# A change to a kernel

A Trainium2 kernel in raw Bass. Each change is traced through the code before it is run; then its result is given, and at the end why.

## The inputs

From the reference program:

~~~python
kernel_name = 'mk_sandwich_d1_jaxref_r4_687e42'
~~~

The reference program's inputs, by name, type and shape:

~~~text
L0_attn_x: float32 [8, 512, 256]
L0_attn_W_in: float32 [1088, 256]
L0_attn_dw_weight: float32 [512, 4]
L0_attn_dw_bias: float32 [512]
L0_attn_W_bc: float32 [4096, 512]
L0_attn_W_out: float32 [256, 512]
L0_attn_skip: float32 [512]
L0_attn_A_log: float32 [32, 32]
L0_attn_dt_bias: float32 [32]
L0_ffn_W1: float32 [1024, 256]
L0_ffn_b1: float32 [1024]
L0_ffn_W2: float32 [256, 1024]
L0_ffn_b2: float32 [256]
~~~

## The kernel

This version passes the check below. Parts that the changes do not touch are left out, as marked.

~~~python
from contextlib import ExitStack
import concourse.bass as bass
from concourse import mybir
F32 = mybir.dt.float32
ALU = mybir.AluOpType
ACT = mybir.ActivationFunctionType
AX = mybir.AxisListType
P = 128
B, T, D = 8, 512, 256
TT = T // P
KD = D // P
DI = 512
KI = DI // P
H, N, DH = 32, 32, 16
HP = P // N
HG = H // HP
NJ = 4
TAPS = 4
FF = 1024
KF = FF // P
C = 64
NC = T // C
PAIRS = NC // 2
# ... lines 24 to 29 left out
    def __init__(self, ctx, nc, name, per, step=1, credited=True):
        self.sem, self.per, self.step = ctx.enter_context(nc.semaphore(name)), per, step
        self.given = per if credited else 0
    def at(self, b, item):
        return (b * self.per + self.given + item + 1) * self.step
class Own:
    def __init__(self, sem):
        self.sem, self.n = sem, 0
    def one(self):
        self.n += 1
        return 1
# ... lines 41 to 44 left out
def project(nc, a, dram):
    with ExitStack() as ctx:
        def sb(name, shape):
            return ctx.enter_context(nc.sbuf_tensor(name, shape, F32))
        def sem(name):
            return ctx.enter_context(nc.semaphore(name))
        ident = sb("p_ident", [P, P])
        w_in = sb("w_in", [P, KD, 2 * DI + 2 * H])
# ... lines 53 to 77 left out
        ps_x = [ctx.enter_context(nc.psum_tensor(f"ps_x{k}", [P, T], F32)) for k in range(KD)]
        BANKS = 3
        ps_w = [ctx.enter_context(nc.psum_tensor(f"ps_w{k}", [P, T], F32)) for k in range(BANKS)]
        ps_l = ctx.enter_context(nc.psum_tensor("ps_l", [P, T], F32))
        ps_u = [ctx.enter_context(nc.psum_tensor(f"ps_u{k}", [P, T], F32)) for k in range(2)]
        def sig(name, per, step=1, credited=True):
            return Signal(ctx, nc, "p_" + name, per, step, credited)
# ... lines 85 to 114 left out
        with nc.Block() as block:
# ... lines 116 to 131 left out
                    sp.dma_start(dram["valT"][b], val.ap()).then_inc(val_stored.sem, val_stored.step)
# ... lines 133 to 151 left out
            def _(pe):
# ... lines 153 to 155 left out
                def transpose_xn(b):
                    pe.wait_ge(xn_ready.sem, xn_ready.at(b, TT - 1))
                    pe.wait_ge(xnT_ready.sem, xnT_ready.at(b, -1))
                    for k in range(KD):
                        for t in range(TT):
                            mm = pe.transpose(ps_x[k][:, t * P:(t + 1) * P], xn[:, t, k * P:(k + 1) * P], ident.ap())
                    mm.then_inc(xT_made.sem, xT_made.step)
                def tile(b, i):
# ... lines 164 to 170 left out
                    for k in range(KD):
                        mm = pe.matmul(ps_w[i % BANKS].ap(), w_in[:, k, col:col + P], xnT[:, k, :],
                                       start=(k == 0), stop=(k == KD - 1))
                    mm.then_inc(tile_made.sem, tile_made.step)
                def body(b, last):
                    pe.wait_ge(xnT_ready.sem, xnT_ready.at(b, KD - 1))
                    pe.wait_ge(logit_ready.sem, logit_ready.at(b, -1))
                    for k in range(KD):
                        mm = pe.matmul(ps_l[0:2 * H, :], w_in[:, k, 2 * DI:2 * DI + 2 * H], xnT[:, k, :],
# ... lines 180 to 186 left out
                    for t in range(TT):
                        pe.wait_ge(val_ready.sem, val_ready.at(b, KI - 1))
                        pe.wait_ge(u_ready.sem, u_ready.at(b, t - 2))
                        for k in range(KI):
                            mm = pe.transpose(ps_u[t % 2][:, k * P:(k + 1) * P], val[:, k, t * P:(t + 1) * P], ident.ap())
# ... lines 192 to 244 left out
            def _(dve):
# ... lines 246 to 254 left out
                def layernorm(b):
# ... lines 256 to 260 left out
                    for t in range(TT):
                        ins = dve.bn_aggr(mv[:, t, :], stats[:, t, :])
# ... lines 263 to 270 left out
                def convolve(b, taps_):
                    for k in taps_:
                        for i in range(KI):
# ... lines 274 to 279 left out
                            else:
                                ins = dve.scalar_tensor_tensor(out=conv[:, i, :], in0=src, scalar=taps[:, i, k:k + 1],
# ... lines 282 to 344 left out
def mix(nc, a, dram):
    LAST = HG - 1
    HALF = HG // 2
    SEG = NJ * HP * T // P
    STEPS = C // HALF
    with ExitStack() as ctx:
        def sb(name, shape):
            return ctx.enter_context(nc.sbuf_tensor("m_" + name, shape, F32))
        def ps(name):
            return ctx.enter_context(nc.psum_tensor("m_ps_" + name, [P, T], F32))
        def sem(name):
            return ctx.enter_context(nc.semaphore("m_" + name))
        def sig(name, per, step=1, credited=True):
            return Signal(ctx, nc, "m_" + name, per, step, credited)
        ident = sb("ident", [P, P])
        head_sum = sb("head_sum", [P, N])
        causal = sb("causal", [P, C])
        carry = sb("carry", [P, NC, C])
        A = sb("A", [P, HG])
        nA = sb("nA", [P, HG])
        one = sb("one", [P, 1])
        psi = sb("psi", [P, 2, 2, HG, NC, C + 1])
        shear = sb("shear", [P, 2, HG, T])
        prod = sb("prod", [P, 2, 2, HALF * NC])
        e_end = sb("e_end", [P, 2, HG, NC])
        w_bc = sb("w_bc", [P, NJ, KI, P])
        valT = sb("valT", [P, KI, T])
        u = sb("u", [P, 2, TT, HP * DH])
        raw = [sb(f"raw{s}", [P, NJ, T]) for s in range(2)]
        sq = sb("sq", [P, 2, T])
        scale = sb("scale", [P, NJ, T])
        rows_ = sb("rows", [P, T])
        compact = sb("compact", [P, SEG])
        factor = sb("factor", [P, SEG])
        k = [sb(f"k{s}", [P, 2, T]) for s in range(2)]
        q = [sb(f"q{s}", [P, 2, T]) for s in range(2)]
        det = [sb(f"det{s}", [P, T]) for s in range(2)]
# ... lines 382 to 387 stand in the diff
        end = sb("end", [P, 2, NC])
        coef = sb("coef", [P, 2, 2, NC])
        y = sb("y", [P, T])
        ps_a = [ps(f"a{n}") for n in range(2)]
        ps_s = ps("s")
        ps_g = ctx.enter_context(nc.psum_tensor("m_ps_g", [P, HP, T], F32))
        ps_y = ps("y")
        def ps_dX(c):
            col = PAIRS * C + c // 2 * 2 * DH
            return ps_g[:, 2 + c % 2, col:col + 2 * DH].rearrange("p (r d) -> p r d", r=2)
        consts_in = sem("consts_in")
        const_set = sem("const_set")
        w_in = [sig(f"w_in{j}", HG, 16) for j in range(NJ)]
        val_in = [sig(f"val_in{kt}", 1, 16) for kt in range(KI)]
        val_used = [sig(f"val_used{kt}", 1) for kt in range(KI - 1)]
        u_in = [sig(f"u_in{s}", HG // 2, 16) for s in range(2)]
        n_alpha_in = [sig(f"n_alpha_in{n}", HP, 16) for n in range(2)]
        beta_in = [sig(f"beta_in{n}", HP, 16) for n in range(HG)]
        e_end_in = sig("e_end_in", HP, 16)
        factor_in = sig("factor_in", 3 * HG, 16)
        beta_scaled = sig("beta_scaled", HG)
        stepped = sig("stepped", 2)
        gd_in = [sig(f"gd_in{s}", HG // 2 * HP, 16) for s in range(2)]
        log_ready = sig("log_ready", HG)
        sum_ready = sig("sum_ready", HG)
        det_ready = sig("det_ready", HG)
        a_made = sig("a_made", HG * NJ)
        raw_ready = sig("raw_ready", HG * NJ)
        sq_ready = sig("sq_ready", HG * NJ)
        sums_made = sig("sums_made", HG * NJ)
        norm_ready = sig("norm_ready", HG)
        rows_ready = sig("rows_ready", HG)
        compact_in = sig("compact_in", HG * NJ, 16)
        rows_stored = sig("rows_stored", HG, 16)
        scale_in = sig("scale_in", HG * HP, 16)
        scaled = sig("scaled", HG)
        raw_used = sig("raw_used", HG)
        k_ready = sig("k_ready", HG)
        q_ready = sig("q_ready", HG)
        g_made = sig("g_made", HG)
        g_ready = sig("g_ready", HG * 2)
# ... lines 429 to 434 stand in the diff
        X_ready = sig("X_ready", HG * (NC - 1))
        y_made = sig("y_made", HG)
        y_ready = sig("y_ready", HG)
        y_stored = sig("y_stored", HG * HP, 16)
        steps_dve, own_dve = sem("steps_dve"), sem("own_dve")
        def chunks(v):
            return v.rearrange("p (c t) -> p c t", c=NC)
        def by_chunk(v):
            return v.ap().rearrange("p r (c t) -> p r c t", c=NC)
        def over_rows_of(v):
            return chunks(v).unsqueeze(1).to_broadcast([P, 2, NC, C])
        def spread(src, parts=N):
            return src.unsqueeze(0).to_broadcast([parts, *src.shape])
        with nc.Block() as block:
            @block.sync
            def _(sp):
                for dst, name in ((ident, "ident"), (head_sum, "head_sum"), (A, "a_log")):
                    sp.dma_start(dst.ap(), a[name]).then_inc(consts_in, 16)
                for odd in range(2):
                    half = slice(odd * C, (odd + 1) * C)
                    sp.dma_start(causal[half, :], a["causal"][half, half]).then_inc(consts_in, 16)
                for s in (*w_in, *val_in, *u_in, *n_alpha_in, *beta_in, *gd_in, e_end_in, factor_in, compact_in, rows_stored,
                          scale_in):
                    sp.sem_inc(s.sem, s.given * s.step)
                def heads(name, b, h, groups):
                    return dram[name][b].rearrange("(g h) t -> h g t", h=HP)[h, groups]
                def load_u(b, group):
                    heads_of_group = slice(group * HP * DH, (group + 1) * HP * DH)
                    sp.dma_start(u[:, group % 2], dram["u"][b][:, :, heads_of_group]
                                 ).then_inc(u_in[group % 2].sem, u_in[group % 2].step)
                def load_val(b, kt):
                    sp.dma_start(valT[:, kt, :], dram["valT"][b][:, kt, :]).then_inc(val_in[kt].sem, val_in[kt].step)
                def load_n_alpha(b, half):
                    groups = slice(half * HALF, (half + 1) * HALF)
                    for h in range(HP):
                        sp.dma_start(shear[h * N:(h + 1) * N, 1, groups, :],
                                     spread(heads("n_alpha", b, h, groups))).then_inc(n_alpha_in[half].sem, n_alpha_in[half].step)
                def load_beta(b, group):
                    for h in range(HP):
                        sp.dma_start(shear[h * N:(h + 1) * N, 0, group, :],
                                                           spread(dram["beta"][b, group * HP + h])).then_inc(beta_in[group].sem, beta_in[group].step)
                def load_e_end(b):
                    for h in range(HP):
                        sp.dma_start(e_end[h * N:(h + 1) * N, 0, :, :], spread(heads("e_end", b, h, slice(0, HG)))).then_inc(e_end_in.sem, e_end_in.step)
# ... lines 479 to 522 left out
                def body(b, last):
                    for group in range(HG):
                        ahead = not (last and group == LAST)
                        if not last:
# ... lines 527 to 530 left out
                            if group == LAST - 1:
                                for kt in range(KI):
                                    if kt < KI - 1:
                                        sp.wait_ge(val_used[kt].sem, val_used[kt].at(b, 0))
                                    else:
                                        sp.wait_ge(a_made.sem, a_made.at(b, HG * NJ - 1))
                                    load_val(b + 1, kt)
                        if ahead:
# ... lines 539 to 541 left out
                            load_u(*((b, group + 1) if group < LAST else (b + 1, 0)))
                        if not (last and group >= LAST - 1):
                            two_on = (b, group + 2) if group < LAST - 1 else (b + 1, group + 2 - HG)
                            load_factor(*two_on)
                            sp.wait_ge(coef_ready.sem, coef_ready.at(b, group))
                            load_gd(*two_on)
                    if not last:
                        load_e_end(b + 1)
                over_rows(sp, body)
            @block.tensor
            def _(pe):
                for s in (a_made, *val_used, sums_made, g_made, kT_made, dX_made, y_made, even_outputs):
# ... lines 554 to 573 stand in the diff
                    pe.matmul(ps_s[j * N:(j + 1) * N, :], head_sum.ap(), sq[:, j % 2, :],
# ... lines 575 to 598 stand in the diff
                    pe.wait_ge(g_ready.sem, g_ready.at(b, group * 2 - 1))
                    for part in range(2):
                        for pair in range(PAIRS):
# ... lines 602 to 615 stand in the diff
                            mm = pe.matmul(ps_y[h * N:h * N + DH, c * C:(c + 1) * C],
                                           u[rows_of(c), s, c // 2, h * DH:(h + 1) * DH],
# ... lines 618 to 623 stand in the diff
                    pe.wait_ge(y_ready.sem, y_ready.at(b, group - 1))
# ... lines 625 to 665 stand in the diff
                own_a = sem("own_act")
                act.activation(A.ap(), A.ap(), ACT.Exp).then_inc(own_a, 1)
                act.wait_ge(own_a, 1)
                act.activation(nA.ap(), A.ap(), ACT.Copy, scale=-1.0).then_inc(own_a, 1)
                act.wait_ge(own_a, 2)
                def scale_beta(b, group):
                    act.wait_ge(beta_in[group].sem, beta_in[group].at(b, HP - 1))
                    act.activation(shear[:, 0, group, :], shear[:, 0, group, :], ACT.Copy,
                                                  scale=A[:, group:group + 1]).then_inc(beta_scaled.sem, beta_scaled.step)
                def evacuate(b, group, j, loads=True):
                    s = group % 2
                    if j == 0:
                        act.wait_ge(raw_used.sem, raw_used.at(b, group - 2))
                    act.wait_ge(a_made.sem, a_made.at(b, group * NJ + j))
                    act.wait_ge(sums_made.sem, sums_made.at(b, group * NJ + j - 2))
                    act.activation(sq[:, j % 2, :], ps_a[j % 2].ap(), ACT.Square).then_inc(sq_ready.sem, sq_ready.step)
                    act.activation(raw[s][:, j, :], ps_a[j % 2].ap(), ACT.Copy).then_inc(raw_ready.sem, raw_ready.step)
                    if loads:
                        act.dma_start(w_bc[:, j, :, :].rearrange("p k m -> p (k m)"),
                                      a["w_bcT"][(group + 1) % HG, j]).then_inc(w_in[j].sem, w_in[j].step)
                def norms(b, group):
                    act.wait_ge(sums_made.sem, sums_made.at(b, group * NJ + NJ - 1))
                    act.wait_ge(compact_in.sem, compact_in.at(b, group * NJ - 1))
                    act.activation(rows_.ap(), ps_s.ap(), ACT.Sqrt).then_inc(norm_ready.sem, norm_ready.step)
                def copy_kT(b, group):
                    for part in range(2):
# ... lines 692 to 697 stand in the diff
                    act.activation(y.ap(), ps_y.ap(), ACT.Copy).then_inc(y_ready.sem, y_ready.step)
                    act.wait_ge(y_ready.sem, y_ready.at(b, group))
                    for h in range(HP):
                        act.dma_start(dram["yT"][b, group, h * DH:(h + 1) * DH, :],
                                      y[h * N:h * N + DH, :]).then_inc(y_stored.sem, y_stored.step)
                def det_log(b, group):
                    s = group % 2
                    act.wait_ge(gd_in[s].sem, gd_in[s].at(b, (group // 2 + 1) * HP - 1))
                    act.activation(det[s].ap(), det[s].ap(), ACT.Ln, bias=one[:, :],
                                   scale=nA[:, group % HG:group % HG + 1]).then_inc(log_ready.sem, log_ready.step)
                def det_inverse(b, group):
                    act.wait_ge(sum_ready.sem, sum_ready.at(b, group))
                    act.activation(det[group % 2].ap(), det[group % 2].ap(), ACT.Exp,
                                   scale=-1.0).then_inc(det_ready.sem, det_ready.step)
                for group in range(HALF):
                    scale_beta(0, group)
                for j in range(NJ):
                    evacuate(0, 0, j)
                norms(0, 0)
                for group in range(HALF, HG):
                    scale_beta(0, group)
                det_log(0, 0)
                det_inverse(0, 0)
                for j in range(NJ):
# ... lines 722 to 752 stand in the diff
            def _(dve):
                for s in (stepped, sum_ready, rows_ready, scaled, raw_used, k_ready, q_ready, g_ready,
                          coef_ready, X_ready):
                    dve.sem_inc(s.sem, s.given * s.step)
                dve.memset(one.ap(), 1.0).then_inc(const_set, 1)
                dve.memset(e_end.ap(), 1.0).then_inc(const_set, 1)
                dve.memset(factor.ap(), 1.0).then_inc(const_set, 1)
                dve.memset(ps_y.ap(), 0.0).then_inc(const_set, 1)
# ... lines 761 to 771 left out
                psi_t = [psi.ap().rearrange("p r k g c t -> p r k (g c) t")[:, :, :, n * HALF * NC:(n + 1) * HALF * NC, :]
                         for n in range(2)]
                shear_t = [shear.ap().rearrange("p k g (c t) -> p k (g c) t", c=NC)[:, :, n * HALF * NC:(n + 1) * HALF * NC, :]
                           for n in range(2)]
                def start_psi(b, half):
                    dve.wait_ge(n_alpha_in[half].sem, n_alpha_in[half].at(b, HP - 1))
                    dve.wait_ge(beta_scaled.sem, beta_scaled.at(b, half * HALF + HALF - 1))
# ... lines 779 to 781 left out
                def step_psi(b, half, first, last):
                    for i in range(first, last):
# ... lines 784 to 786 left out
                        if i % 2 == 0:
                            dve.tensor_tensor(prod.ap(), psi_t[half][:, :, :, :, t],
                                              shear_t[half][:, :, :, t].unsqueeze(1).to_broadcast([P, 2, 2, HALF * NC]),
                                              ALU.mult).then_inc(steps.sem, steps.one())
                        else:
                            ins = dve.tensor_tensor(psi_t[half][:, :, :, :, t + 1], psi_t[half][:, :, :, :, t],
                                                    prod[:, :, ::-1, :], ALU.add)
                            ins.then_inc(steps.sem, steps.one()) if t < C - 1 else ins.then_inc(stepped.sem, stepped.step)
                def step_rows(b, half, t):
# ... lines 796 to 801 left out
                    for row in range(2):
                        dve.wait_ge(steps.sem, before + 1 + row)
                        ins = dve.tensor_tensor(psi_t[half][:, row, :, :, t + 1], psi_t[half][:, row, :, :, t],
# ... lines 805 to 835 left out
                def body(b, last):
                    for group in range(HG):
# ... lines 838 to 841 left out
                        if last and half == 0:
                            done = end_at
                        def advance(n):
                            nonlocal done
                            n = min(n, end_at - done)
                            if n and done == 0:
                                start_psi(psi_b, half)
                            step_psi(psi_b, half, done, done + n)
                            done += n
                        dve.wait_ge(scale_in.sem, scale_in.at(b, (group + 1) * HP - 1))
                        dve.wait_ge(raw_ready.sem, raw_ready.at(b, group * NJ + 1))
                        dve.tensor_tensor(r4[:, 0:2, :], r4[:, 0:2, :], scale[:, 0:2, :], ALU.mult).then_inc(own.sem, own.one())
                        b_scaled = own.n
                        advance(1)
                        dve.wait_ge(raw_ready.sem, raw_ready.at(b, group * NJ + 3))
                        dve.tensor_tensor(r4[:, 2:4, :], r4[:, 2:4, :], scale[:, 2:4, :], ALU.mult).then_inc(scaled.sem, scaled.step)
                        advance(1)
                        dve.wait_ge(own.sem, b_scaled)
                        dve.wait_ge(kT_made.sem, kT_made.at(b, 2 * (group - 2) + 1))
                        dve.wait_ge(g_made.sem, g_made.at(b, group - 2))
                        dve.wait_ge(y_made.sem, y_made.at(b, group - 2))
                        dve.tensor_tensor(by_chunk(k[s]), over_rows_of(r4[:, 0, :]),
                                          psi[:, :, 0, group, :, 0:C], ALU.mult).then_inc(own.sem, own.one())
                        kz_made = own.n
                        advance(1)
                        dve.tensor_tensor(by_chunk(kt), over_rows_of(r4[:, 1, :]),
                                          psi[:, :, 1, group, :, 1:], ALU.mult).then_inc(own.sem, own.one())
                        kx_made = own.n
                        advance(1)
                        dve.wait_ge(scaled.sem, scaled.at(b, group))
                        dve.wait_ge(det_ready.sem, det_ready.at(b, group))
# ... lines 873 to 879 stand in the diff
                        dve.wait_ge(own.sem, c_scaled)
                        dve.wait_ge(k_ready.sem, k_ready.at(b, group))
                        dve.tensor_tensor(by_chunk(kt), over_rows_of(r4[:, 2, :]),
                                          psi[:, :, 1, group, :, 1:], ALU.mult).then_inc(own.sem, own.one())
                        advance(1)
                        dve.tensor_tensor(by_chunk(q[s])[:, ::-1], over_rows_of(r4[:, 3, :]),
                                          psi[:, :, 0, group, :, 1:], ALU.mult).then_inc(raw_used.sem, raw_used.step)
                        cz_made = own.n
                        advance(1)
                        dve.wait_ge(own.sem, cz_made)
                        dve.wait_ge(raw_used.sem, raw_used.at(b, group))
# ... lines 891 to 897 stand in the diff
                                          ALU.mult).then_inc(own.sem, own.one())
                        end_made = own.n
                        advance(1)
                        dve.wait_ge(own.sem, end_made)
                        dve.tensor_tensor(coef.ap(), psi[:, ::-1, ::-1, group, :, C].rearrange("p r k c -> p k r c"),
                                          end.ap().unsqueeze(2).to_broadcast([P, 2, 2, NC]),
                                          ALU.mult).then_inc(coef_ready.sem, coef_ready.step)
                        advance(1)
# ... lines 906 to 929 stand in the diff
                            advance(1)
                            dve.wait_ge(own.sem, cross_made)
                            flat = cross.ap().rearrange("p o i d -> p (o i) d")
# ... lines 933 to 938 stand in the diff
                    clear_counts()
                over_rows(dve, body)
def ffn(nc, a, dram, out):
    F32R = mybir.dt.float32r
    with ExitStack() as ctx:
        def sb(name, shape, dt=F32):
            return ctx.enter_context(nc.sbuf_tensor("f_" + name, shape, dt))
        def sem(name):
            return ctx.enter_context(nc.semaphore("f_" + name))
        def sig(name, per, step=1, credited=True):
            return Signal(ctx, nc, "f_" + name, per, step, credited)
# ... lines 950 to 983 left out
        ps_o = [ctx.enter_context(nc.psum_tensor(f"f_ps_o{k}", [P, 2, D], F32)) for k in range(2)]
        ps_x = [ctx.enter_context(nc.psum_tensor(f"f_ps_x{k}", [P, T], F32)) for k in range(KD)]
        ps_h = [ctx.enter_context(nc.psum_tensor(f"f_ps_h{k}", [P, T], F32)) for k in range(2)]
        ps_2 = [ctx.enter_context(nc.psum_tensor(f"f_ps_2{k}", [P, 2, D], F32)) for k in range(2)]
# ... lines 988 to 1008 left out
        g_ready = sig("g_ready", KF)
# ... lines 1010 to 1024 left out
        with nc.Block() as block:
# ... lines 1026 to 1070 left out
            def _(pe):
# ... lines 1072 to 1074 left out
                def project_out(b, s, t):
# ... lines 1076 to 1078 left out
                    for k in range(KI):
                        mm = pe.matmul(ps_o[t // 2][:, t % 2, :], y[s][:, k, t * P:(t + 1) * P], w_out[:, k, :],
# ... lines 1081 to 1083 left out
                def transpose_xn(b):
                    pe.wait_ge(xn_ready.sem, xn_ready.at(b, 0))
                    pe.wait_ge(xl_ready.sem, xl_ready.at(b, -1))
                    for k in range(KD):
                        for t in range(TT):
                            mm = pe.transpose(ps_x[k][:, t * P:(t + 1) * P], xn[:, t, k * P:(k + 1) * P], ident.ap())
# ... lines 1090 to 1099 left out
                def body(b, s, i, left):
                    pe.wait_ge(xl_ready.sem, xl_ready.at(b, KD - 1))
                    for f in range(KF):
                        pe.wait_ge(g_ready.sem, g_ready.at(b, f - 2))
                        for k in range(KD):
                            for part in (xh, xl):
                                mm = pe.matmul(ps_h[f % 2].ap(), t1[:, k, f * P:(f + 1) * P], part[:, k, :],
# ... lines 1107 to 1115 left out
                    for t in range(TT):
                        for f in range(KF):
                            for part in (gh, gl):
                                mm = pe.matmul(ps_2[t // 2][:, t % 2, :], part[:, f, t * P:(t + 1) * P], t2[:, f, :],
                                               start=(f == 0 and part is gh), stop=(f == KF - 1 and part is gl),
                                               skip_group_check=True)
# ... lines 1122 to 1175 left out
            def _(dve):
# ... lines 1177 to 1181 left out
                def moments(src, n, signal):
# ... lines 1183 to 1185 left out
                    for t in range(TT):
                        ins = dve.bn_aggr(mv[n][:, t, :], stats[:, t, :])
                        ins.then_inc(own.sem, own.one()) if t < TT - 1 else ins.then_inc(signal.sem, signal.step)
                def normalise(dst, src, n, count=None):
                    for t in range(TT):
                        ins = dve.tensor_scalar(dst[:, t, :], src(t), mv[n][:, t, 0:1], rstd[n][:, t:t + 1],
# ... lines 1192 to 1245 left out
                def body(b, s, i, left):
# ... lines 1247 to 1259 left out
                    for half_ in range(2):
                        ins = dve.tensor_tensor(o2[:, 2 * half_:2 * half_ + 2, :], ps_2[half_].ap(),
# ... lines 1262 to 1291 left out
def kernel(L0_attn_x, L0_attn_W_in, L0_attn_dw_weight, L0_attn_dw_bias, L0_attn_W_bc, L0_attn_W_out, L0_attn_skip,
# ... lines 1293 to 1299 left out
    w_in = np.asarray(L0_attn_W_in)
    steps = w_in[2 * DI:].reshape(H, 2, D)
    w_bc = np.asarray(L0_attn_W_bc).reshape(HG, HP, NJ, N, KI, P)
# ... lines 1303 to 1326 left out
~~~

## The check

Each version is built for the chip and then run in the instruction-level simulator with its race detector on. The run must end, and the outputs must be finite and agree with the reference within bounds. A version can fail by a data race, a semaphore race, a deadlock, NaN or inf, wrong values, a read of memory that it has not written, or a refusal by the build. The simulator fills memory that was never written with NaN and refuses most reads of bytes that still belong to an earlier tile. The race detector takes semaphore waits and drains, with what follows from them, as order. Queue order serves between TensorE's matmuls and transposes, except in the row-tile case below; on another engine it does not order a compute instruction's write after an earlier compute instruction's read, whatever the distance. It also counts as data races, when nothing orders them, two engines on one PSUM bank and 32-partition quadrant, reads included; two matmuls from different row tiles of one tiling mode into one bank and quadrant; and two Pool instructions in which different Q7 cores both read or both write the same 16 partitions, the cores being counted from each operand's start partition. A wait on an engine's compute instruction covers its earlier compute instructions. Most reads of SBUF or PSUM bytes last written under another tensor's name are refused, padding included.

## Change 1, to the kernel above

~~~diff
--- before.py
+++ after.py
@@ -382,6 +382,7 @@
         kt = sb("kt", [P, 2, T])
         g = sb("g", [P, HP, PAIRS * C])
         kT = sb("kT", [P, 2, T])
+        dX = sb("dX", [P, NC - 1, 2, DH])
         X = sb("X", [P, NC - 1, 2, DH])
         cross = sb("cross", [P, 2, 2, DH])
         V = sb("V", [P, 2, DH])
@@ -429,6 +430,7 @@
         kT_made = sig("kT_made", HG * 2)
         kT_ready = sig("kT_ready", HG * 2)
         dX_made = sig("dX_made", HG)
+        dX_ready = sig("dX_ready", HG)
         passed, sp_passed = sem("passed"), sem("sp_passed")
         even_outputs = sig("even_outputs", HG)
         coef_ready = sig("coef_ready", HG)
@@ -554,20 +556,19 @@
                     pe.sem_inc(s.sem, s.given * s.step)
                 pe.wait_ge(consts_in, 80)
                 pe.wait_ge(const_set, 5)
-                def products(b, group, js):
-                    for j in js:
-                        pe.wait_ge(w_in[j].sem, w_in[j].at(b, group))
-                        pe.wait_ge(raw_ready.sem, raw_ready.at(b, group * NJ + j - 2))
-                        for kt in range(KI):
-                            if group % HG == 0 and j == 0:
-                                pe.wait_ge(val_in[kt].sem, val_in[kt].at(b, group // HG))
-                            mm = pe.matmul(ps_a[j % 2].ap(), w_bc[:, j, kt, :], valT[:, kt, :],
-                                           start=(kt == 0), stop=(kt == KI - 1))
-                            if group % HG == LAST and j == NJ - 1 and kt < KI - 1:
-                                mm.then_inc(val_used[kt].sem, val_used[kt].step)
-                        mm.then_inc(a_made.sem, a_made.step)
-                        if j:
-                            sum_squares(b, group, j - 1)
+                def product(b, group, j, parts):
+                    for kt in parts:
+                        if kt == 0:
+                            pe.wait_ge(w_in[j].sem, w_in[j].at(b, group))
+                            pe.wait_ge(raw_ready.sem, raw_ready.at(b, group * NJ + j - 2))
+                        if group % HG == 0 and j == 0:
+                            pe.wait_ge(val_in[kt].sem, val_in[kt].at(b, group // HG))
+                        mm = pe.matmul(ps_a[j % 2].ap(), w_bc[:, j, kt, :], valT[:, kt, :],
+                                       start=(kt == 0), stop=(kt == KI - 1), skip_group_check=True)
+                        if kt == KI - 1:
+                            mm.then_inc(a_made.sem, a_made.step)
+                        elif group % HG == LAST and j == NJ - 1:
+                            mm.then_inc(val_used[kt].sem, val_used[kt].step)
                 def sum_squares(b, group, j):
                     pe.wait_ge(sq_ready.sem, sq_ready.at(b, group * NJ + j))
                     pe.wait_ge(norm_ready.sem, norm_ready.at(b, group - 1))
@@ -575,24 +576,24 @@
                               start=True, stop=True, skip_group_check=True).then_inc(sums_made.sem, sums_made.step)
                 def rows_of(c):
                     return slice(c % 2 * C, (c % 2 + 1) * C)
-                def scores(s):
-                    for c in range(NC):
-                        cols, into = slice(c * C, (c + 1) * C), slice(c // 2 * C, (c // 2 + 1) * C)
-                        for part in range(2):
-                            for h in range(HP):
-                                heads = slice(h * N, (h + 1) * N)
-                                mm = pe.matmul(ps_g[rows_of(c), h, into], k[s][heads, part, cols], q[s][heads, part, cols],
-                                               start=(part == 0), stop=(part == 1), skip_group_check=True)
-                    mm.then_inc(g_made.sem, g_made.step)
-                def chunk_states(s):
-                    for c in range(NC - 1):
-                        for part in range(2):
-                            for h in range(HP):
-                                heads = slice(c // 2 * P + h * N, c // 2 * P + (h + 1) * N)
-                                mm = pe.matmul(ps_dX(c)[h * N:(h + 1) * N, part, :], kT[rows_of(c), part, heads],
-                                               u[rows_of(c), s, c // 2, h * DH:(h + 1) * DH], start=True, stop=True,
-                                               skip_group_check=True)
-                    return mm
+                def scores(s, c):
+                    cols, into = slice(c * C, (c + 1) * C), slice(c // 2 * C, (c // 2 + 1) * C)
+                    for part in range(2):
+                        for h in range(HP):
+                            heads = slice(h * N, (h + 1) * N)
+                            mm = pe.matmul(ps_g[rows_of(c), h, into], k[s][heads, part, cols], q[s][heads, part, cols],
+                                           start=(part == 0), stop=(part == 1), skip_group_check=True)
+                    if c == NC - 1:
+                        mm.then_inc(g_made.sem, g_made.step)
+                def chunk_states(s, c):
+                    for part in range(2):
+                        for h in range(HP):
+                            heads = slice(c // 2 * P + h * N, c // 2 * P + (h + 1) * N)
+                            mm = pe.matmul(ps_dX(c)[h * N:(h + 1) * N, part, :], kT[rows_of(c), part, heads],
+                                           u[rows_of(c), s, c // 2, h * DH:(h + 1) * DH], start=True, stop=True,
+                                           skip_group_check=True)
+                    if c == NC - 2:
+                        mm.then_inc(dX_made.sem, dX_made.step)
                 def transpose_k(b, group):
                     s = group % 2
                     pe.wait_ge(k_ready.sem, k_ready.at(b, group))
@@ -602,14 +603,29 @@
                             mm = pe.transpose(ps_g[:, part, pair * P:(pair + 1) * P],
                                               k[s][:, part, pair * P:(pair + 1) * P], ident.ap())
                         mm.then_inc(kT_made.sem, kT_made.step)
-                def inner(b, group):
+                def inner(b, group, ahead):
                     s = group % 2
+                    if ahead:
+                        product(b, group + 2, 0, (0, 1))
                     pe.wait_ge(kT_ready.sem, kT_ready.at(b, group * 2 + 1))
                     pe.wait_ge(u_in[s].sem, u_in[s].at(b, group // 2))
                     pe.sem_inc(passed, 1)
-                    chunk_states(s).then_inc(dX_made.sem, dX_made.step)
+                    for c in range(NC - 1):
+                        if ahead and c == NC // 2:
+                            product(b, group + 2, 0, (2,))
+                        chunk_states(s, c)
+                    if ahead:
+                        product(b, group + 2, 0, (3,))
+                    pe.wait_ge(dX_ready.sem, dX_ready.at(b, group))
                     pe.wait_ge(q_ready.sem, q_ready.at(b, group))
-                    scores(s)
+                    for c in range(NC):
+                        scores(s, c)
+                        if ahead and c % 2:
+                            product(b, group + 2, 1, (c // 2,))
+                    if ahead:
+                        sum_squares(b, group + 2, 0)
+                        product(b, group + 2, 2, range(KI))
+                        sum_squares(b, group + 2, 1)
                 def inner_outputs(s, odd):
                     for c in range(odd, NC, 2):
                         for h in range(HP):
@@ -618,6 +634,14 @@
                                            g[rows_of(c), h, c // 2 * C:(c // 2 + 1) * C],
                                            start=(c == 0), stop=True, skip_group_check=True)
                     return mm
+                def outer_outputs(s, c):
+                    cols = slice(c * C, (c + 1) * C)
+                    for part in range(2):
+                        for h in range(HP):
+                            heads = slice(h * N, (h + 1) * N)
+                            pe.matmul(ps_y[h * N:h * N + DH, cols], X[heads, c - 1, part, :],
+                                      q[s][heads, part, cols], start=False, stop=(part == 1),
+                                      skip_group_check=True)
                 def outputs(b, group, more):
                     s = group % 2
                     pe.wait_ge(g_ready.sem, g_ready.at(b, group * 2 + 1))
@@ -625,41 +649,39 @@
                     pe.sem_inc(passed, 1)
                     inner_outputs(s, 0).then_inc(even_outputs.sem, even_outputs.step)
                     if more:
-                        sum_squares(b, group + 2, NJ - 1)
+                        product(b, group + 2, 3, (0,))
                     pe.wait_ge(X_ready.sem, X_ready.at(b, (group + 1) * (NC - 1) - 1))
                     pe.sem_inc(passed, 1)
                     for c in range(1, NC):
-                        cols = slice(c * C, (c + 1) * C)
-                        for part in range(2):
-                            for h in range(HP):
-                                heads = slice(h * N, (h + 1) * N)
-                                mm = pe.matmul(ps_y[h * N:h * N + DH, cols], X[heads, c - 1, part, :],
-                                               q[s][heads, part, cols], start=False, stop=(part == 1),
-                                               skip_group_check=True)
+                        outer_outputs(s, c)
+                        if more and c in (2, 4, 6):
+                            product(b, group + 2, 3, (c // 2,))
+                    if more:
+                        sum_squares(b, group + 2, 2)
                     pe.wait_ge(even_outputs.sem, even_outputs.at(b, group))
                     pe.sem_inc(passed, 1)
                     inner_outputs(s, 1).then_inc(y_made.sem, y_made.step)
+                    if more:
+                        sum_squares(b, group + 2, 3)
                 for group in range(2):
-                    products(0, group, range(NJ))
+                    for j in range(NJ):
+                        product(0, group, j, range(KI))
+                        if j:
+                            sum_squares(0, group, j - 1)
                     sum_squares(0, group, NJ - 1)
                 transpose_k(0, 0)
-                products(0, 2, (0,))
-                inner(0, 0)
+                inner(0, 0, True)
                 def body(b, last):
                     for group in range(HG):
-                        if not (last and group >= LAST - 1):
-                            products(b, group + 2, range(1, NJ))
                         outputs(b, group, not (last and group >= LAST - 1))
                         if not (last and group == LAST):
                             transpose_k(b, group + 1)
-                            if not (last and group >= LAST - 2):
-                                products(b, group + 3, (0,))
-                            inner(b, group + 1)
+                            inner(b, group + 1, not (last and group >= LAST - 2))
                 over_rows(pe, body)
             @block.scalar
             def _(act):
-                for s in (beta_scaled, log_ready, det_ready, raw_ready, sq_ready, norm_ready, kT_ready, y_ready,
-                          y_stored):
+                for s in (beta_scaled, log_ready, det_ready, raw_ready, sq_ready, norm_ready, kT_ready, dX_ready,
+                          y_ready, y_stored):
                     act.sem_inc(s.sem, s.given * s.step)
                 act.wait_ge(consts_in, 80)
                 act.wait_ge(const_set, 5)
@@ -692,6 +714,15 @@
                         act.wait_ge(kT_made.sem, kT_made.at(b, group * 2 + part))
                         act.wait_ge(dX_made.sem, dX_made.at(b, group - 1))
                         act.activation(kT[:, part, :], ps_g[:, part, :], ACT.Copy).then_inc(kT_ready.sem, kT_ready.step)
+                def copy_dX(b, group):
+                    act.wait_ge(dX_made.sem, dX_made.at(b, group))
+                    act.wait_ge(X_ready.sem, X_ready.at(b, group * (NC - 1) - 1))
+                    for odd in range(2):
+                        count = NC // 2 - odd
+                        ins = act.activation(dX[:, odd:NC - 1:2].rearrange("p c r d -> p c (r d)"),
+                                             ps_g[:, 2 + odd, PAIRS * C:PAIRS * C + count * 2 * DH
+                                                  ].rearrange("p (c e) -> p c e", c=count), ACT.Copy)
+                    ins.then_inc(dX_ready.sem, dX_ready.step)
                 def store_y(b, group):
                     act.wait_ge(y_made.sem, y_made.at(b, group))
                     act.wait_ge(y_stored.sem, y_stored.at(b, group * HP - 1))
@@ -722,31 +753,39 @@
                     evacuate(0, 1, j)
                 norms(0, 1)
                 copy_kT(0, 0)
+                copy_dX(0, 0)
                 evacuate(0, 2, 0)
                 det_log(0, 1)
+                evacuate(0, 2, 1)
+                evacuate(0, 2, 2)
+                det_inverse(0, 1)
                 def body(b, last):
                     for group in range(HG):
                         unit = group + 1
                         more = not (last and group >= LAST - 1)
                         here = not (last and group == LAST)
-                        loads = not (last and group == LAST - 2)
+                        ahead = not (last and group >= LAST - 2)
                         if more:
-                            evacuate(b, group + 2, 1, loads)
-                            evacuate(b, group + 2, 2, loads)
-                        if not last:
-                            scale_beta(b + 1, group)
-                        if here:
-                            det_inverse(b, unit)
-                        if more:
-                            evacuate(b, group + 2, 3, loads)
+                            evacuate(b, group + 2, 3, not (last and group == LAST - 2))
                             norms(b, group + 2)
                         if here:
                             copy_kT(b, unit)
                         store_y(b, group)
-                        if not (last and group >= LAST - 2):
+                        if here:
+                            copy_dX(b, unit)
+                        if ahead:
                             evacuate(b, group + 3, 0, not (last and group == LAST - 3))
                         if more:
                             det_log(b, group + 2)
+                        if not last and group == 0:
+                            scale_beta(b + 1, 0)
+                        if not last and group < LAST:
+                            scale_beta(b + 1, group + 1)
+                        if ahead:
+                            evacuate(b, group + 3, 1, not (last and group == LAST - 3))
+                            evacuate(b, group + 3, 2, not (last and group == LAST - 3))
+                        if more:
+                            det_inverse(b, group + 2)
                 over_rows(act, body)
                 act.wait_ge(y_stored.sem, y_stored.at(B - 1, HG * HP - 1))
             @block.vector
@@ -873,7 +912,6 @@
                         dve.tensor_tensor(r4[:, 2:4, :], r4[:, 2:4, :],
                                           det[s].ap().unsqueeze(1).to_broadcast([P, 2, T]), ALU.mult).then_inc(own.sem, own.one())
                         c_scaled = own.n
-                        advance(1)
                         dve.wait_ge(own.sem, kx_made)
                         dve.tensor_tensor(k[s].ap(), k[s].ap(), kt.ap(), ALU.add).then_inc(k_ready.sem, k_ready.step)
                         advance(1)
@@ -891,7 +929,6 @@
                         dve.tensor_tensor(q[s][:, 0, :], kt[:, 1, :], q[s][:, 0, :], ALU.subtract).then_inc(own.sem, own.one())
                         advance(1)
                         dve.tensor_tensor(q[s][:, 1, :], q[s][:, 1, :], kt[:, 0, :], ALU.subtract).then_inc(q_ready.sem, q_ready.step)
-                        advance(1)
                         det_end = chunks(det[s].ap())[:, :, C - 1]
                         dve.wait_ge(e_end_in.sem, e_end_in.at(b, HP - 1))
                         dve.tensor_tensor(end.ap(), det_end.unsqueeze(1).to_broadcast([P, 2, NC]), e_end[:, :, group, :],
@@ -906,24 +943,16 @@
                         if not (last and group == LAST):
                             scales(b, group + 1, advance)
                         dve.wait_ge(y_made.sem, y_made.at(b, group - 1))
-                        for two in range(2):
-                            heads = slice(two * 2, two * 2 + 2)
-                            dve.wait_ge(g_made.sem, g_made.at(b, group))
-                            dve.tensor_tensor(g[:, heads, :].rearrange("p h (c t) -> p h c t", c=PAIRS),
-                                              ps_g[:, heads, 0:PAIRS * C].rearrange("p h (c t) -> p h c t", c=PAIRS),
-                                              causal.ap().unsqueeze(1).unsqueeze(1).to_broadcast([P, 2, PAIRS, C]),
-                                              ALU.mult).then_inc(g_ready.sem, g_ready.step)
-                            advance(1)
-                        dve.wait_ge(dX_made.sem, dX_made.at(b, group))
+                        dve.wait_ge(dX_ready.sem, dX_ready.at(b, group))
                         dve.wait_ge(coef_ready.sem, coef_ready.at(b, group))
                         dve.wait_ge(y_made.sem, y_made.at(b, group - 1))
                         for c in range(NC - 1):
                             if c:
-                                dve.tensor_tensor(V.ap(), ps_dX(c), X[:, c - 1], ALU.add).then_inc(own.sem, own.one())
+                                dve.tensor_tensor(V.ap(), dX[:, c], X[:, c - 1], ALU.add).then_inc(own.sem, own.one())
                                 v_made = own.n
                                 advance(1)
                                 dve.wait_ge(own.sem, v_made)
-                            into = V.ap() if c else ps_dX(0)
+                            into = V.ap() if c else dX[:, 0]
                             dve.tensor_tensor(cross.ap(), coef[:, :, :, c].unsqueeze(3).to_broadcast([P, 2, 2, DH]),
                                               into.unsqueeze(1).to_broadcast([P, 2, 2, DH]), ALU.mult).then_inc(own.sem, own.one())
                             cross_made = own.n
@@ -933,6 +962,14 @@
                             dve.tensor_tensor(X[:, c], flat[:, 0:4:3], flat[:, 1:3], ALU.subtract).then_inc(X_ready.sem, X_ready.step)
                             advance(1)
                             dve.wait_ge(X_ready.sem, X_ready.at(b, group * (NC - 1) + c))
+                        for two in range(2):
+                            heads = slice(two * 2, two * 2 + 2)
+                            dve.wait_ge(g_made.sem, g_made.at(b, group))
+                            dve.tensor_tensor(g[:, heads, :].rearrange("p h (c t) -> p h c t", c=PAIRS),
+                                              ps_g[:, heads, 0:PAIRS * C].rearrange("p h (c t) -> p h c t", c=PAIRS),
+                                              causal.ap().unsqueeze(1).unsqueeze(1).to_broadcast([P, 2, PAIRS, C]),
+                                              ALU.mult).then_inc(g_ready.sem, g_ready.step)
+                            advance(1)
                         if not (last and group == LAST):
                             log_sum(b, group + 1)
                         advance(end_at - done)
~~~

### Trace

**Step 1, hunks in order.**
- SBUF `dX` [128,7,2,16] is added, and signal `dX_ready` (per row 8).
- `products` becomes `product(b, group, j, parts)`, on `ps_a`, `w_in`, `raw_ready`, `val_in`, `val_used`, `a_made`.
- `scores` and `chunk_states` become per-chunk; `g_made` goes on c=7, `dX_made` on c=6.
- `inner` interleaves products 0, 1, 2 of group+2 and waits `dX_ready` before scores.
- `outputs` interleaves product 3 and `sum_squares` 2, 3; `outer_outputs` is split out.
- PE's prologue and body are rewritten to match.
- ACT credits `dX_ready`, gains `copy_dX`, and reorders `evacuate`, `scale_beta`, `det_inverse`.
- DVE loses two `advance(1)`, reads `dX` instead of PSUM, and masks `g` after the X loop.

**Step 2, the shape of `copy_dX`.** Does it gather the right columns? `ps_dX(c)` is bank 2 + c%2 at column 256 + (c//2)·32. For odd=0, `dX[:, 0:7:2]` is chunks 0,2,4,6; count is 4, source columns 256..383. For odd=1 the chunks are 1,3,5; count is 3, columns 256..351. Both sides are [128, count, 32]. Chunk states write four 32-partition blocks and both parts, so every byte is written. ScalarE may read PSUM and write SBUF. DVE then reads `dX[:, c]` as [128,2,16], the shape of `V`. All agree.

**Step 3, order around `dX`.** `dX_ready` is credited with 8 by ACT's list and rises once per group, on the second copy, which covers the first. At group 0, `X_ready.at(0, -1)` is (56-1+1)=56, the credit. At group 3 ACT waits for X entry 20, the last of group 2; every `V` and `cross` read of `dX` precedes that entry on DVE, and its wait covers them. The overwrite is therefore ordered, by `act.wait_ge(X_ready.sem, X_ready.at(b, group * (NC - 1) - 1))`.

**Step 4, banks 2 and 3.** Could scores collide with the ACT copy? Scores for h=2,3 write these banks, but `pe.wait_ge(dX_ready.sem, dX_ready.at(b, group))` stands before. Between `dX_made` and that wait only product part 3 runs, into `ps_a[0]`. DVE's mask reads follow `g_made`, hence follow the copy. The next chunk states follow `transpose_k`'s wait on `g_ready.at(b, group*2-1)`, both masks of the former group. DVE no longer reads dX in PSUM. Row tiles: chunk states use the 64-row half c%2 and bank c%2 together; scores use row tile h and bank h. No shared bank within one mode.

**Step 5, accumulation bits.** Does an interleaved `start` clear an open group? The PSUM page of the Trainium skill says a first matmul clears a whole bank on its quadrants. Product 0 is open across chunk states, which use banks of `ps_g`; product 1 is open in `ps_a[1]` across scores; product 3 in `ps_a[1]` across `ps_y` work. `sum_squares` uses `ps_s`. Product 2 runs whole. Parts run (0,1),(2),(3); 0..3 at c=1,3,5,7; and 0, then 1,2,3 at c=2,4,6. Each has one start and one stop, so no sum is cut.

**Step 6, `ps_a`, `sq`, `w_bc`, `valT`.** `product(j)` waits `raw_ready` two back, which follows both ACT reads of that bank. `sq[:, j % 2]` is rewritten after `sums_made` two back. w_bc reloads follow `a_made`, now on kt=3. The load flag for the last group is `group == LAST - 3` where the evacuation is of group+3, and LAST-2 where it is group+2; both name group 7. `val_used` rises on kt 0..2 of group 7, j=3, within `outputs(5)`, before `product(b, 8, 0, ...)` needs row b+1. Weight waits: `w_in` precedes `raw_ready` at kt=0, and the scores' weights `k` were waited for by `transpose_k`.

**Step 7, deadlock in the prologue.** PE `inner(0)` needs raw(1,2), kT, then dX from ACT. ACT does `copy_kT`, `copy_dX`, `evacuate(2,0)` on `raw_used(0)`, `det_log(1)`, `evacuate(2,1)`, `evacuate(2,2)`. PE supplies a_made(2,1) during scores after raw(1,3), then sums(2,0) after sq(2,0), then product 2 after raw(2,0). `det_inverse(0,1)` needs the sum at the end of DVE group 0, which needs g_made(0), dX_ready(0) and log_ready(1), all earlier. It moves on.

**Step 8, a middle group, g=3.** ACT: evacuate(5,3), norms(5), copy_kT(4), store_y(3), copy_dX(4), evacuate(6,0), det_log(5), scale_beta, evacuate(6,1), (6,2), det_inverse(5). PE: outputs(3) with product(5,3), transpose_k(4), inner(4) with products (6,0..2). `sum_squares(5,2)` needs sq(5,2), from ACT's body 2. The final `sum_squares(5,3)` needs evacuate(5,3), which needs a_made from the outer loop and sums(5,1). evacuate(6,0) needs raw_used(4); DVE group 4 reaches that with det_ready(4) from ACT's body 2. `det_inverse(5)` needs the end of DVE group 4, which needs scores(4), dX_ready(4), log_ready(5): none behind it in ACT's queue. PE finishes scores(4) with raw(5,3). No cycle.

**Step 9, `scale_beta` one group early.** Order stays 0,1 | 2 | ... | 7, so `beta_scaled` counts keep their meaning. Could the load it awaits sit behind ACT? The lines that issue `load_beta` in SP's body are left out. What is printed around them, `coef_ready.at(b, group)`, comes from DVE groups whose det_ready ACT has already given. Nothing printed closes a cycle; this remains the unseen part.

**Step 10, DVE.** The removed `advance(1)` calls carried no wait for the neighbours: `kx_made`, `c_scaled` and `end_made` are still awaited, and the remaining `advance(1)` calls, with `advance(end_at - done)` for any rest, make up the steps. The mask of `g` still follows `y_made.at(b, group - 1)`, so inner outputs have finished with the former `g`; X rewrites have the same guard.

**Step 11, the end.** On the last row, PE's `ahead` for inner(6) and ACT's `ahead` at group 5 are both false; `more` stops at 5 on both; `det_inverse` reaches group 7. Counts match. SBUF grows 896 bytes per partition onto about 185 KiB, and one semaphore is added to about 63; both fit.

**Step 12, weighing.** No fault is found. The riskiest new access is ACT's read of banks 2 and 3 beside the scores, closed by PE's `dX_ready` wait. The remaining doubt is the unprinted SP load order against the earlier `scale_beta`. The forecast is a pass.

Verdict before the run: it passes the check (chance of passing: 82 in 100).

### Result

The version passed the check. It also gave the right result on a Trainium2 chip.

## Why change 1 passed

A near version failed with a data race:

~~~text
PsumBankConflict: PSUM bank conflict (core 0): DVE READ(m_ps_g) and the earlier PE WRITE(m_ps_g) both use PSUM bank 5, partitions 0-31, and nothing orders them: the earlier instruction is PE instruction #468 and engine DVE is only synchronized with PE instructions through #443.
Prior Instruction I-1790 :  PE Matmult out=[dt.float32@m_ps_g_set+1088:[[2048, 64], [1, 64]]] in=[dt.float32@m_q0_set+66176:[[1024, 32], [1, 64]], dt.float32@m_k0_set+66176:[[1024, 32], [1, 64]]] start_tensor_calc=False stop_tensor_calc=True tile_size=(32, 64) tile_position=(64, 0) 
[cut]
~~~

From that version to this one (the hunks that bear on the fault; 2 others are left out):

~~~diff
--- before.py
+++ after.py
@@ -383,4 +383,5 @@
         g = sb("g", [P, HP, PAIRS * C])
         kT = sb("kT", [P, 2, T])
+        dX = sb("dX", [P, NC - 1, 2, DH])
         X = sb("X", [P, NC - 1, 2, DH])
         cross = sb("cross", [P, 2, 2, DH])
@@ -430,4 +431,5 @@
         kT_ready = sig("kT_ready", HG * 2)
         dX_made = sig("dX_made", HG)
+        dX_ready = sig("dX_ready", HG)
         passed, sp_passed = sem("passed"), sem("sp_passed")
         even_outputs = sig("even_outputs", HG)
@@ -615,4 +617,5 @@
                     if ahead:
                         product(b, group + 2, 0, (3,))
+                    pe.wait_ge(dX_ready.sem, dX_ready.at(b, group))
                     pe.wait_ge(q_ready.sem, q_ready.at(b, group))
                     for c in range(NC):
@@ -678,6 +681,6 @@
             @block.scalar
             def _(act):
-                for s in (beta_scaled, log_ready, det_ready, raw_ready, sq_ready, norm_ready, kT_ready, y_ready,
-                          y_stored):
+                for s in (beta_scaled, log_ready, det_ready, raw_ready, sq_ready, norm_ready, kT_ready, dX_ready,
+                          y_ready, y_stored):
                     act.sem_inc(s.sem, s.given * s.step)
                 act.wait_ge(consts_in, 80)
@@ -712,4 +715,13 @@
                         act.wait_ge(dX_made.sem, dX_made.at(b, group - 1))
                         act.activation(kT[:, part, :], ps_g[:, part, :], ACT.Copy).then_inc(kT_ready.sem, kT_ready.step)
+                def copy_dX(b, group):
+                    act.wait_ge(dX_made.sem, dX_made.at(b, group))
+                    act.wait_ge(X_ready.sem, X_ready.at(b, group * (NC - 1) - 1))
+                    for odd in range(2):
+                        count = NC // 2 - odd
+                        ins = act.activation(dX[:, odd:NC - 1:2].rearrange("p c r d -> p c (r d)"),
+                                             ps_g[:, 2 + odd, PAIRS * C:PAIRS * C + count * 2 * DH
+                                                  ].rearrange("p (c e) -> p c e", c=count), ACT.Copy)
+                    ins.then_inc(dX_ready.sem, dX_ready.step)
                 def store_y(b, group):
                     act.wait_ge(y_made.sem, y_made.at(b, group))
@@ -742,4 +754,5 @@
                 norms(0, 1)
                 copy_kT(0, 0)
+                copy_dX(0, 0)
                 evacuate(0, 2, 0)
                 det_log(0, 1)
@@ -759,10 +772,14 @@
                             copy_kT(b, unit)
                         store_y(b, group)
+                        if here:
+                            copy_dX(b, unit)
                         if ahead:
                             evacuate(b, group + 3, 0, not (last and group == LAST - 3))
                         if more:
                             det_log(b, group + 2)
-                        if not last:
-                            scale_beta(b + 1, group)
+                        if not last and group == 0:
+                            scale_beta(b + 1, 0)
+                        if not last and group < LAST:
+                            scale_beta(b + 1, group + 1)
                         if ahead:
                             evacuate(b, group + 3, 1, not (last and group == LAST - 3))
@@ -929,14 +944,14 @@
                             scales(b, group + 1, advance)
                         dve.wait_ge(y_made.sem, y_made.at(b, group - 1))
-                        dve.wait_ge(dX_made.sem, dX_made.at(b, group))
+                        dve.wait_ge(dX_ready.sem, dX_ready.at(b, group))
                         dve.wait_ge(coef_ready.sem, coef_ready.at(b, group))
                         dve.wait_ge(y_made.sem, y_made.at(b, group - 1))
                         for c in range(NC - 1):
                             if c:
-                                dve.tensor_tensor(V.ap(), ps_dX(c), X[:, c - 1], ALU.add).then_inc(own.sem, own.one())
+                                dve.tensor_tensor(V.ap(), dX[:, c], X[:, c - 1], ALU.add).then_inc(own.sem, own.one())
                                 v_made = own.n
                                 advance(1)
                                 dve.wait_ge(own.sem, v_made)
-                            into = V.ap() if c else ps_dX(0)
+                            into = V.ap() if c else dX[:, 0]
                             dve.tensor_tensor(cross.ap(), coef[:, :, :, c].unsqueeze(3).to_broadcast([P, 2, 2, DH]),
                                               into.unsqueeze(1).to_broadcast([P, 2, 2, DH]), ALU.mult).then_inc(own.sem, own.one())
~~~

The place that could break is `ps_g`, banks `h` = 2 and 3, which hold both the dX columns and score columns. The PSUM page's rule decides it: two engines may not touch one bank and 32-partition quadrant at once, even at other columns.

Before change 1, DVE masked `g` first, behind `g_made`, so its `ps_dX(c)` reads came after all scores. The near version starts the X loop without that mask and, of this group's PE signals, waits only for `dX_made`, while PE goes on to `scores`.

Its message fits. Offset 1088 is 1024 + 64, so `h` = 2, column 64. With `tile_position=(64, 0)` and `stop_tensor_calc=True` this is `scores` for chunk 2, part 1. The DVE instruction is cut off; it is likely an X-loop read of an even `ps_dX(c)`. PE #443 is likely the last chunk state, #468 a score after it.

This version lets ACT copy dX to SBUF. PE holds the scores at `pe.wait_ge(dX_ready.sem, dX_ready.at(b, group))`, and DVE reads `dX[:, c]` behind the same signal. DVE's only remaining `ps_g` reads are the masks, behind `g_made`. The copy's overwrite of `dX` waits for the former group's last X entry.

The trace in hindsight. Step 4 decided it, with step 3 closing the overwrite of `dX`: scores wait for the copy and DVE leaves dX in PSUM alone. Recounted: 56 and entry 20 in step 3, columns 256..383 and 256..351 in step 2, raw entries (1,2), (1,3) and (5,3) in steps 7 and 8, 896 bytes, about 185 KiB and 63 semaphores in step 11. Step 9 rested on left-out SP lines for `load_beta`; the pass settles that doubt for the simulator, and the separately reported right result on a chip agrees. Steps 7, 8 and 10 also lean on `log_sum` and `end_at`, whose definitions are not printed.

To carry over. When a change moves a PSUM read ahead of the wait that used to cover later TensorE writes into the same bank and quadrant, check that those writes now wait for the read, even where the columns are disjoint.
